# A change to a kernel

A Trainium2 kernel in raw Bass. Each change is traced through the code before it is run; then its result is given, and at the end why.

## The inputs

From the reference program:

~~~python
kernel_name = 'mk_gnn_preln_d1_gnn_r8_cac31f'
_drawn_inputs = setup_inputs
def setup_inputs(seed: int=0):
    np.random.seed(seed)
    _w = jnp.asarray
    def _rec_inputs():
        import jax
        import jax.numpy as jnp
        _gk = jax.random.key(seed)
        x = -0.0003713 + 1 * jax.random.normal(jax.random.fold_in(_gk, 1), (6250, 128), jnp.float32)
        _s = jax.random.randint(jax.random.fold_in(_gk, 2), (50000,), 0, 6250, jnp.int32)
        _d = jax.random.randint(jax.random.fold_in(_gk, 3), (50000,), 0, 6250, jnp.int32)
        _loop = jnp.arange(6250, dtype=jnp.int32)
        src = jnp.concatenate([_s, _d, _loop])
        dst = jnp.concatenate([_d, _s, _loop])
        _o = jnp.argsort(dst, stable=True)
        src = src[_o]
        dst = dst[_o]
        edge_type_8 = jax.random.randint(jax.random.fold_in(_gk, 12), (106250,), 0, 8, jnp.int32)
        return (x, src, dst, edge_type_8)
    x, src, dst, edge_type_8 = _rec_inputs()
    def _L0_gnn_setup():
        import jax, jax.numpy as jnp
        import numpy as np
        N_NODES = 12500
        N_EDGES = 75000
        DIM = 128
        NUM_RELS = 8
        key = jax.random.key(seed)
        k_x, k_ei, k_et, k_w, k_root = jax.random.split(key, 5)
        x = jax.random.normal(k_x, (N_NODES, DIM), dtype=jnp.float32)
        edge_index = jax.random.randint(k_ei, (2, N_EDGES), 0, N_NODES, dtype=jnp.int64)
        edge_type = jax.random.randint(k_et, (N_EDGES,), 0, NUM_RELS, dtype=jnp.int64)
        W = jax.random.normal(k_w, (NUM_RELS, DIM, DIM), dtype=jnp.float32) * 0.05
        W_root = jax.random.normal(k_root, (DIM, DIM), dtype=jnp.float32) * 0.05
        bias = jnp.zeros((DIM,), dtype=jnp.float32)
        return {'x': x, 'W': W, 'W_root': W_root, 'bias': bias, 'edge_index': edge_index, 'edge_type': edge_type}
    _L0_gnn_all = _L0_gnn_setup()
    _L0_gnn_in = {k: v for k, v in _L0_gnn_all.items() if k in ('W', 'W_root', 'bias')}
    del _L0_gnn_all
    return {'x': x, 'src': src, 'dst': dst, 'edge_type_8': edge_type_8, 'L0_gnn_W': _L0_gnn_in['W'], 'L0_gnn_W_root': _L0_gnn_in['W_root'], 'L0_gnn_bias': _L0_gnn_in['bias']}
def setup_inputs(seed=0):
    import zlib
    import numpy as np
    out = dict(_drawn_inputs(seed))
    spreads = {'L0_gnn_bias': (0.0, 0.1)}
    factors = {}
    for name, (base, spread) in spreads.items():
        noise = np.random.default_rng([zlib.crc32(name.encode()), seed]).standard_normal(out[name].shape)
        drawn = base * np.exp(spread * noise) if base else spread * noise
        out[name] = jnp.asarray(drawn.astype(out[name].dtype))
    for name, factor in factors.items():
        out[name] = (out[name] * factor).astype(out[name].dtype)
    return out
~~~

## The kernel

This version passes the check below. Parts that the changes do not touch are left out, as marked.

~~~python
from contextlib import ExitStack
from math import ceil, floor, sqrt
import numpy as np
import concourse.bass as bass
from concourse import mybir
P = 128
F = 128
R = 8
N = 6250
E = 106250
WHOLE = 48
SPARE = 5
RAW = P + SPARE
TILES = WHOLE + ceil((E - WHOLE * P) / RAW)
GT = 3
GROUPS = 5
IT = GT * GROUPS
BLK = 116
ITERS = ceil(TILES / IT)
BLOCKS = ceil(N / BLK)
LAG = 2
GALL = ceil(TILES / GT)
ENDG = (ITERS - 1) * GROUPS
TAILB = range(BLOCKS - LAG - 2, BLOCKS)
ENDB = TAILB[0]
ENDI = ITERS - 2
EARLY = ENDI * GROUPS
LASTN = N - (BLOCKS - 1) * BLK
LC = N // P
REST = N - P * LC
REST_CUTS = (0, REST // 16 * 16, REST)
NORM_CUTS = [0, 4] + list(range(10, 47, 6)) + [LC + 1]
NORM_STEPS = len(NORM_CUTS) - 1
# ... lines 34 to 40 stand in the diff
RG = RC // GT
CHUNKS = ceil(TILES / RC)
ROWS_L = TILES - (CHUNKS - 1) * RC
PAD_DST = N
PAD_TYPE = 31
EPS = 1e-5
NODES_PER_TILE = N * RAW / E
FLAT = 6.0
PLACES = 8
def start_of(t):
    return t * P if t <= WHOLE else WHOLE * P + (t - WHOLE) * RAW
def window(j):
    a, b = j * NODES_PER_TILE, (j + 1) * NODES_PER_TILE
# ... lines 54 to 60 left out
SPAN = RING * BLK
TRASH = ceil(BLOCKS * SEG / P) * P
INV_STEPS = 3
ADDS = R + 1
VW = F + 4
XG = 8
AHEAD = LAG + 3
FIRST = 2 * GROUPS
# ... lines 69 to 87 left out
assert XG * GT > IT and XG <= 2 * GROUPS and N < 1 << NODE_BITS and WHOLE >= XG * GT and RC % GT == 0 and ROWS_L % GT == 0
def rgcn(nc, x, src, dst, etype, w, w_root, bias, out):
    f32, bf16, i32 = mybir.dt.float32, mybir.dt.bfloat16, mybir.dt.int32
    ALU, ACT, AX = mybir.AluOpType, mybir.ActivationFunctionType, mybir.AxisListType
    table = nc.dram_tensor("h_table", [N, F], f32, kind="Internal").ap()
    sums = nc.dram_tensor("segment_sums", [TRASH + P, VW], f32, kind="Internal").ap()
    with ExitStack() as ctx:
        def sb(name, shape, dt=f32):
            return ctx.enter_context(nc.sbuf_tensor(name, shape, dt))
# ... lines 97 to 100 left out
        x_all = sb("x_all", [P, BLOCKS, F])
        h_all = sb("h_all", [P, BLOCKS, F])
# ... lines 103 to 138 left out
        base = sb("base", [P, max(CHUNKS * RG, ITERS * GROUPS)])
        near = sb("near", [P, ITERS * GROUPS])
        laps = sb("laps", [P, GALL])
        at_i = sb("at_i", [1, ITERS, PLACES], i32)
        hg = sb("hg", [P, 2 * IT, F])
        onehot = sb("onehot", [P, IT, OHW])
        loophot = sb("loophot", [GT * SLOTS, GROUPS, WIN], bf16)
# ... lines 146 to 150 left out
        h_own = sb("h_own", [P, F])
# ... lines 152 to 156 left out
        tail_term = sb("tail_term", [BLK, R, F])
        w_sb = sb("w_sb", [P, R, F])
        wr_sb = sb("wr_sb", [P, F])
        bias_sb = sb("bias_sb", [1, F])
# ... lines 161 to 170 left out
        dev = sb("dev", [P, ITERS * GROUPS])
        in_group = sb("in_group", [RC, GT])
        from_node = sb("from_node", [RC, 1])
        to_node = sb("to_node", [RC, 1])
        row_bad = sb("row_bad", [RC, 4, CHUNKS])
        row_ok = sb("row_ok", [RC, CHUNKS])
        row_gap = sb("row_gap", [RC, 4, CHUNKS])
        ext = sb("ext", [P, CHECKS])
        bad = sb("bad", [P, CHECKS])
        bad1 = sb("bad1", [P, 1])
        flag = sb("flag", [1, 1], i32)
        g_src = sb("g_src", [P, 1], i32)
        g_dst = sb("g_dst", [P, 1], i32)
        g_typ = sb("g_typ", [P, 1], i32)
# ... lines 185 to 201 stand in the diff
        zp = pb("zp", [P, 512])
        own_part = fin[:, 0, 0:R // 2 * BLK].rearrange("p (r n) -> p r n", r=R // 2)
        cntT = zp[0:BLK, P:P + R]
        cnt1 = zp[0:BLK, P + R:P + 2 * R]
        ownT = zp[:, 256:256 + BLK]
        src0_in, consts_in = sem("src0_in"), sem("consts_in")
        edges_in = [sem("src_in"), sem("dst_in"), sem("type_in")]
        x_in = [sem(f"x_in{c}") for c in range(NORM_STEPS)]
        pads, ident_made, iota_made, laps_made, low_made, rows_made = (
            sem("pads"), sem("ident_made"), sem("iota_made"), sem("laps_made"), sem("low_made"), sem("rows_made"))
        eps_made, ones_made, zeros_made, ring_cleared, top_made = (
            sem("eps_made"), sem("ones_made"), sem("zeros_made"), sem("ring_cleared"), sem("top_made"))
# ... lines 214 to 233 left out
        fold_done, summed, slot_clear = sem("fold_done"), sem("summed"), sem("slot_clear")
        own_T, own_sb, own_part_made, blk_made = sem("own_T"), sem("own_sb"), sem("own_part_made"), sem("blk_made")
        cnt_T, inv_step = sem("cnt_T"), sem("inv_step")
        z_low, z_root, z_high = sem("z_low"), sem("z_root"), sem("z_high")
        term_added, y_ready, stored = sem("term_added"), sem("y_ready"), sem("stored")
# ... lines 239 to 252 left out
        def static(i, value=0):
            return isinstance(i, int) and i == value
        def tiles_in(i, q):
            return GT if not isinstance(i, int) else max(0, min(GT, TILES - i * IT - q * GT))
        def block_of(i, lag):
            return i - lag if not isinstance(i, int) or 0 <= i - lag < BLOCKS else None
# ... lines 259 to 264 left out
        def from_x(i, q):
            return isinstance(i, int) and i * GROUPS + q < XG
# ... lines 267 to 271 left out
        def terms_before(b):
            return (ADDS - 1) * b
        def settled(eng):
            eng.sem_inc(passed, 1)
        def run_iterations(eng, iteration, end, before_loop=lambda: None):
# ... lines 277 to 279 left out
            for i in range(STATICS, ENDI):
# ... lines 281 to 292 left out
        tail_roots = acc_flat[0:BLK, 1536:1536 + len(TAILB) * F]
        tail_zs = [zp[0:BLK, k * F:(k + 1) * F] for k in range(len(TAILB))]
        tail_by_dve = [R // 2 if b == BLOCKS - 1 else R for b in TAILB]
        tail_cntT = [acc_flat[0:BLK, at:at + n * R].rearrange("p (b r) -> p b r", r=R) for at, n in ((2048, 2), (1536, 1), (2048, 1))]
        by_iteration = lambda v: v[:, 0:ITERS * GROUPS].rearrange("p (i q) -> p i q", q=GROUPS)
        heads_of = ident[0:RC, 0:RC].rearrange("p (g j) -> p g j", j=GT)
        @block.sync
        def _(sp):
            def rows_of(v, t, rows, chunks, w, step=RAW):
                ap = [[step, rows], [1, w]] if chunks is None else [[step, rows], [RC * step, chunks], [1, w]]
                return bass.AP(v.tensor, start_of(t), ap)
            def chunks(a, v):
                w, done = RAW + (a == 1), edges_in[a]
                sp.dma_start(e_rows_i[0:WHOLE, a, 0, 0:w], rows_of(v, 0, WHOLE, None, w, P)).then_inc(done, 16)
                sp.dma_start(e_rows_i[WHOLE:RC, a, 0, 0:w], rows_of(v, WHOLE, RC - WHOLE, None, w)).then_inc(done, 16)
                sp.dma_start(e_rows_i[:, a, 1:CHUNKS - 1, 0:w], rows_of(v, RC, RC, CHUNKS - 2, w)).then_inc(done, 16)
                sp.dma_start(e_rows_i[0:ROWS_L - 1, a, CHUNKS - 1, 0:w],
                             rows_of(v, RC * (CHUNKS - 1), ROWS_L - 1, None, w)).then_inc(done, 16)
                sp.dma_start(e_rows_i[ROWS_L - 1:ROWS_L, a, CHUNKS - 1, 0:EDGES_L],
                             rows_of(v, TILES - 1, 1, None, EDGES_L)).then_inc(done, 16)
# ... lines 313 to 341 left out
            for step, (dest, rows, done) in enumerate(((h_all, table, h_blocks_in), (x_all, x, x_blocks_in))):
                for c in range(LOADS):
# ... lines 344 to 346 left out
                    for a, e in zip(BLK_CUTS[:-1], BLK_CUTS[1:]):
                        sp.dma_start(dest[a:e, c * CH:c * CH + full, :], blocks[a:e, :, :]).then_inc(done, 16)
                sp.wait_ge(pads, 6)
                sp.dma_start(dest[0:LASTN, BLOCKS - 1, :], rows[(BLOCKS - 1) * BLK:N, :]).then_inc(done, 16)
# ... lines 351 to 360 left out
            with sp.If(general):
                sp.dma_start(sums.rearrange("(p a) c -> p a c", p=P),
                             zeros[:, 0:VW].unsqueeze(1).to_broadcast([P, (TRASH + P) // P, VW])).then_inc(g_zeroed, 16)
                def edges(t, n, before):
                    if before is not None:
# ... lines 366 to 374 left out
                def block_io(b, n, before):
                    if before is not None:
                        sp.wait_ge(g_stored, before)
                    sp.dma_start(g_s[0:n, :, :], sums[bass.ds(b * SEG, n * R), :]
                                 .rearrange("(n r) c -> n r c", r=R)).then_inc(g_sums_in, 16)
                    sp.dma_start(g_x[0:n, :], x[bass.ds(b * BLK, n), :]).then_inc(g_in, 16)
                    sp.wait_ge(g_y, b + 1)
                    sp.dma_start(out[bass.ds(b * BLK, n), :], g_out[0:n, :]).then_inc(g_stored, 16)
# ... lines 383 to 389 left out
        def _(pool):
# ... lines 391 to 411 left out
            for t in range(TILES):
# ... lines 413 to 422 left out
                nc.gpsimd.indirect_dma_start(
                    out=hg[:, slot_of(t), :], out_offset=None, in_=x if g < XG else table,
# ... lines 425 to 427 left out
            with pool.If(general):
# ... lines 429 to 435 left out
                with pool.Fori(0, RAW_TILES) as t:
                    pool.wait_ge(g_idx_ready, t + 1)
                    settled(pool)
                    nc.gpsimd.indirect_dma_start(
                        out=g_h[:, 0:F], out_offset=None, in_=table,
# ... lines 441 to 443 left out
                    nc.gpsimd.indirect_dma_start(
                        out=sums, out_offset=bass.IndirectOffsetOnAxis(ap=g_put[:, :], axis=0),
                        in_=g_v[:, :], in_offset=None, compute_op=ALU.add).then_inc(g_added, 16)
        @block.scalar
        def _(act):
# ... lines 449 to 499 left out
            def tile_h(q):
                act.wait_ge(t_norm_ready, q + 1)
                for t in range(q * GT, (q + 1) * GT):
                    nc.scalar.activation(hg[:, slot_of(t), :], hg[:, slot_of(t), :], ACT.Relu, bias=t_nmr[:, t:t + 1],
                                         scale=t_rstd[:, t:t + 1]).then_inc(t_h_ready, 1)
            def loop_onehot(g, q, wait_for=None):
                if wait_for is not None:
                    act.wait_ge(loop_key_ready, wait_for)
                if static(g):
                    act.wait_ge(iota_made, 1)
                    act.wait_ge(ones_made, 3)
                elif not isinstance(g, int) or g >= GROUPS:
                    act.wait_ge(group_summed, g - GROUPS + 1)
                if not static(g):
                    act.wait_ge(loophot_ready, g)
                nc.scalar.activation(loop_far[:, :], iota[0:GT * SLOTS, :], ACT.Abs,
                                     bias=loop_key[:, bass.ds(g, 1)], scale=-1.0).then_inc(loop_far_ready, 1)
                act.wait_ge(loop_far_ready, g + 1)
                nc.scalar.activation(loophot[:, q, :], loop_far[:, :], ACT.Relu,
                                     bias=ones[0:GT * SLOTS, 0:1], scale=-1.0).then_inc(loophot_ready, 1)
# ... lines 520 to 526 stand in the diff
            def clear(b, slot, a):
                if a:
                    act.wait_ge(cnt_T, b + 1)
                    act.wait_ge(own_part_made, 2 * b + 2)
                else:
                    act.wait_ge(blk_made, 2 * b + 2)
# ... lines 533 to 540 stand in the diff
                        if g + 1 < XG:
                            tile_deviations(g + 1)
                        tile_h(g)
                    if static(i) and q == 1:
                        for c in range(1, CHUNKS):
                            typed_offsets(c)
                    if static(i, 1) and q == 3:
                        clear_columns(2)
                    if static(g):
# ... lines 550 to 561 stand in the diff
                        act.wait_ge(tail_T, 1)
                        nc.scalar.activation(tail_hT[:, :, :].rearrange("p b n -> p (b n)"), tailT,
                                             ACT.Copy).then_inc(tail_hT_ready, 1)
                    if part_at(i, q, 3, 4) is not None:
                        keys_to_float(part_at(i, q, 3, 4))
            def tail_terms(b, inverses):
                k = b - ENDB
                act.wait_ge(tail_inv_step, INV_STEPS * inverses)
                if k:
                    act.wait_ge(tail_z, k)
                for half, z_done in ((0, z_low), (1, z_high))[:tail_by_dve[k] // (R // 2)]:
                    act.wait_ge(z_done, b + 1)
                    for r in range(half * (R // 2), (half + 1) * (R // 2)):
                        at = (r % (R // 2)) * F
                        last = nc.scalar.activation(tail_term[:, r, :], fin[0:BLK, half, at:at + F], ACT.Copy,
                                                    scale=tail_inv[:, k, r:r + 1])
                    last.then_inc(tail_terms_made, 1)
            def end():
                b0, b1, b2, b3 = TAILB
                loop_onehot(EARLY + 1, 1)
                loop_onehot(EARLY + 2, 2)
                tail_terms(b0, 1)
                loop_onehot(EARLY + 3, 3)
                tail_terms(b1, 1)
                loop_onehot(EARLY + 4, 4)
# ... lines 587 to 595 left out
            with act.If(general):
                def block_h(b, n):
                    if not static(b):
# ... lines 599 to 614 left out
        def _(dve):
# ... lines 616 to 639 left out
            def tile_moments(q):
                for t in range(q * GT, (q + 1) * GT):
                    dve.wait_ge(gathered[t], 16)
                    last = nc.vector.bn_stats(t_stats[:, t, :], hg[:, slot_of(t), :])
# ... lines 644 to 805 left out
            def windows_in_ring():
                dve.wait_ge(low_made, 1)
                dve.wait_ge(base_ready, 1)
                low_of = low[:, :].unsqueeze(2).to_broadcast([P, ITERS, GROUPS])
# ... lines 810 to 814 left out
                nc.vector.tensor_scalar(near[:, EARLY:], near[:, EARLY:], float(BLK), None, ALU.max).then_inc(near_step, 1)
# ... lines 816 to 820 left out
            def places():
                dve.wait_ge(laps_T, 1)
                for p0, p1 in ((2, GROUPS), (GROUPS, (ITERS - 1) * GROUPS), ((ITERS - 1) * GROUPS, GALL + 2)):
                    rows, cols = slice(p0 // GROUPS, (p1 - 1) // GROUPS + 1), slice(p0 % GROUPS, (p1 - 1) % GROUPS + 1)
# ... lines 825 to 832 left out
            def places_of(i, q0=0, q1=GROUPS):
# ... lines 834 to 836 left out
            def onehots(i, q, n, between):
                g = i * GROUPS + q
                if isinstance(g, int) and g in PART_GROUPS:
                    dve.wait_ge(key_ready, PART_GROUPS.index(g) + 1)
                    dve.wait_ge(loop_key_ready, PART_GROUPS.index(g) + 1)
                for j in range(n):
                    t = q * GT + j
                    a, e = WINDOWS[j]
                    nc.vector.tensor_scalar(onehot[:, t, 0:(e - a) * R].rearrange("p (r n) -> p r n", r=R), by_node[:, :, a:e],
                                            key_f[:, bass.ds(i * IT + t, 1)], None,
                                            ALU.is_equal).then_inc(onehot_ready, 1)
                    if between:
                        between.pop(0)()
            def add_group(g, q, place, cleared_slots=None):
                at = bass.ds(place, WINN)
                if cleared_slots is not None:
                    dve.wait_ge(slot_clear, cleared_slots)
                if not static(g):
                    dve.wait_ge(group_added, g)
                dve.wait_ge(group_summed, g + 1)
                nc.vector.tensor_tensor(ring[:, :, :, at], ring[:, :, :, at],
                                        acc[:, q, :, :].rearrange("p a (r n) -> p a r n", r=R),
                                        ALU.add).then_inc(group_added, 1)
            def finish_sums(b, groups):
                dve.wait_ge(group_added, groups)
                def fold():
                    k = b // RING
                    nc.vector.tensor_tensor(ring[:, :, :, 0:WINN], ring[:, :, :, 0:WINN], ring[:, :, :, SPAN:],
                                            ALU.add).then_inc(fold_done, 1)
                    dve.wait_ge(fold_done, 2 * k + 1)
                    if isinstance(b, int) and b + RING >= BLOCKS:
                        return
                    nc.vector.memset(ring[:, :, :, SPAN:], 0.0).then_inc(fold_done, 1)
                    dve.wait_ge(fold_done, 2 * k + 2)
                if not isinstance(b, int):
                    with dve.If((b % RING) == 0):
                        fold()
                elif b % RING == 0:
                    fold()
# ... lines 876 to 882 stand in the diff
                        dve.wait_ge(term_added, terms_before(b - 1) + R // 2 + 1)
                    if half == 1:
                        dve.wait_ge(blk_made, 2 * b + 1)
                    nc.vector.scalar_tensor_tensor(out=own_part, in0=ring[:, 1, rs, slot], scalar=LOOP_FLAG / 2,
                                                   in1=ownT.unsqueeze(1).to_broadcast([P, R // 2, BLK]),
                                                   op0=ALU.is_ge, op1=ALU.mult).then_inc(own_part_made, 1)
                    if not static(b):
                        dve.wait_ge(z_done, b)
                    dve.wait_ge(own_part_made, 2 * b + half + 1)
# ... lines 892 to 898 stand in the diff
                    dve.wait_ge(inv_step, INV_STEPS * b + 1)
                    nc.vector.scalar_tensor_tensor(out=cnt1, in0=cntT, scalar=1.0, in1=unflag[:, :],
                                                   op0=ALU.max, op1=ALU.add).then_inc(inv_step, 1)
                def inverse():
                    if not static(b):
                        dve.wait_ge(y_ready, b)
                    dve.wait_ge(inv_step, INV_STEPS * b + 2)
                    nc.vector.reciprocal(inv[:, :], cnt1).then_inc(inv_step, 1)
                return [without_flag, at_least_one, inverse]
            def add_terms(b, terms):
                x_b = x_all[0:BLK, bass.ds(b, 1), :].rearrange("p a f -> p (a f)")
                def term(k):
                    def step():
                        done = y_ready if k == ADDS - 1 else term_added
                        if k == 0:
                            if static(b):
                                dve.wait_ge(x_blocks_in, 16 * (LOADS * (len(BLK_CUTS) - 1) + 1))
                            dve.wait_ge(z_root, b + 1)
                            nc.vector.tensor_tensor(x_b, zp[0:BLK, 0:F], x_b, ALU.add).then_inc(done, 1)
                            return
                        r = k - 1
                        if r == 0:
                            dve.wait_ge(z_low, b + 1)
                            dve.wait_ge(inv_step, INV_STEPS * (b + 1))
                        if r == R // 2:
                            dve.wait_ge(z_high, b + 1)
                        dve.wait_ge(term_added, terms_before(b) + k)
                        at = (r % (R // 2)) * F
                        nc.vector.scalar_tensor_tensor(out=x_b, in0=fin[0:BLK, r // (R // 2), at:at + F],
                                                       scalar=inv[:, r:r + 1], in1=x_b,
                                                       op0=ALU.mult, op1=ALU.add).then_inc(done, 1)
                    return step
                return [term(k) for k in terms]
            def iteration(i):
                b, done = block_of(i, LAG), block_of(i, LAG + 1)
                at = None if static(i) else places_of(i)
# ... lines 935 to 949 stand in the diff
                        tile_scales(g + 1)
                    if static(i):
                        if q == 0:
                            windows_in_ring()
                        if q == 1:
                            places()
                            at = places_of(i, 2)
# ... lines 957 to 967 stand in the diff
                        loops_differ(part_at(i, q, 0, 2))
                    if part_at(i, q, 0, 4) is not None:
                        extremes(part_at(i, q, 0, 4))
                    if part_at(i, q, 1, 0) is not None:
                        ranks_and_words(part_at(i, q, 1, 0))
                    if part_at(i, q, 1, 2) is not None:
                        spare_into_hole(part_at(i, q, 1, 2), 0)
                    if part_at(i, q, 2, 0) is not None:
                        spare_into_hole(part_at(i, q, 2, 0), 1)
                    if part_at(i, q, 2, 2) is not None:
                        spare_into_hole(part_at(i, q, 2, 2), 2)
                    if part_at(i, q, 2, 4) is not None:
                        loop_tops(part_at(i, q, 2, 4))
                    if part_at(i, q, 3, 0) is not None:
                        spare_into_hole(part_at(i, q, 3, 0), 3)
                        spare_into_hole(part_at(i, q, 3, 0), 4)
                    if part_at(i, q, 3, 3) is not None:
                        split_words(part_at(i, q, 3, 3))
                    if part_at(i, q, 3, 4) is not None:
                        loop_keys(part_at(i, q, 3, 4))
                    if static(i, 2) and q == 0:
                        loops_differ(0)
                    if static(i, 2) and q == 4:
                        extremes(0)
                    if static(i, STATICS - 2) and q == 1:
                        row_gaps()
                    if static(i, STATICS - 2) and q == 2:
                        row_limits()
                    if static(i, STATICS - 1):
# ... lines 997 to 1032 left out
            PLACE_LIMITS = ((dev[:, 0:GALL], ALU.max, LIVE * BLK - WINN + 0.5), (dev[:, 0:GALL], ALU.min, -0.5),
                            (dev[:, EARLY:GALL], ALU.min, BLK - 0.5), (base[:, 0:1], ALU.max, 0.5))
# ... lines 1035 to 1057 left out
            def in_turn(steps):
                for step in steps:
                    step()
            def make_last_half(b, half):
                slot = slice((b % RING) * BLK, (b % RING) * BLK + BLK)
                h_b = tail_hT[:, b - ENDB, :].unsqueeze(1).to_broadcast([P, R // 2, BLK])
                rs = slice(half * (R // 2), (half + 1) * (R // 2))
                if half == 0:
                    dve.wait_ge(summed, b + 1)
                    if b == ENDB:
                        dve.wait_ge(tail_hT_ready, 1)
                dve.wait_ge((z_low, z_high)[half], b)
                nc.vector.scalar_tensor_tensor(out=blk[:, rs, :], in0=ring[:, 1, rs, slot], scalar=LOOP_FLAG / 2, in1=h_b,
                                               op0=ALU.is_ge, op1=ALU.mult).then_inc(own_part_made, 1)
                dve.wait_ge(own_part_made, 2 * b + half + 1)
                nc.vector.tensor_tensor(blk[:, rs, :], ring[:, 0, rs, slot], blk[:, rs, :], ALU.add).then_inc(blk_made, 1)
# ... lines 1074 to 1076 left out
            def last_inverses(k, b, n):
                at = slice(b - ENDB, b - ENDB + n)
# ... lines 1079 to 1081 left out
                dve.wait_ge(tail_inv_step, INV_STEPS * k + 1)
                nc.vector.scalar_tensor_tensor(out=tail_cnt1[:, at, :], in0=tail_cntT[k], scalar=1.0, in1=tail_unflag[:, at, :],
                                               op0=ALU.max, op1=ALU.add).then_inc(tail_inv_step, 1)
                dve.wait_ge(tail_inv_step, INV_STEPS * k + 2)
                nc.vector.reciprocal(tail_inv[:, at, :], tail_cnt1[:, at, :]).then_inc(tail_inv_step, 1)
                dve.wait_ge(tail_inv_step, INV_STEPS * (k + 1))
            def add_last_terms(b):
                k = b - ENDB
# ... lines 1090 to 1092 left out
                    dve.wait_ge(z_high, b + 1)
                for j, r in enumerate(range(tail_by_dve[k], R)):
                    if j:
                        dve.wait_ge(term_added, terms_before(ENDB) + j)
                    at = (r % (R // 2)) * F
                    nc.vector.scalar_tensor_tensor(out=x_all[0:BLK, b, :], in0=fin[0:BLK, r // (R // 2), at:at + F],
                                                   scalar=tail_inv[:, k, r:r + 1], in1=x_all[0:BLK, b, :],
                                                   op0=ALU.mult, op1=ALU.add).then_inc(term_added, 1)
                if tail_by_dve[k] < R:
                    dve.wait_ge(term_added, terms_before(ENDB) + R - tail_by_dve[k])
                dve.wait_ge(tail_z, k + 1)
                nc.vector.tensor_tensor(x_all[0:BLK, b, :], tail_zs[k], x_all[0:BLK, b, :], ALU.add).then_inc(y_ready, 1)
            def end():
# ... lines 1106 to 1120 stand in the diff
                onehots(ENDI, 3, GT, [])
                add_group(EARLY + 1, 1, at[3])
                add_last_terms(b0)
                onehots(ENDI, 4, GT, [])
                add_group(EARLY + 2, 2, at[4])
                add_last_terms(b1)
                for q in range(2):
                    onehots(ITERS - 1, q, GT, [])
                add_group(EARLY + 3, 3, at_last[0])
                dve.wait_ge(bad_sum, 1)
                nc.vector.tensor_scalar(flag[:, :], badT, 1.0, None, ALU.min).then_inc(flag_ready, 1)
                add_group(EARLY + 4, 4, at_last[1])
                finish_sums(b2, ENDG)
                make_last_block(b2)
                last_inverses(1, b2, 1)
                add_group(ENDG, 0, at_last[2])
                add_group(ENDG + 1, 1, at_last[3])
# ... lines 1138 to 1146 left out
            with dve.If(general):
# ... lines 1148 to 1151 left out
                chained(nc.vector.memset(g_h[:, F:VW], 0.0), 1)
                chained(nc.vector.memset(g_h[:, F:F + 1], 1.0), 2)
                dve.wait_ge(g_const, 3)
                TILE_STEPS = 6
                def edge_tile(t):
                    s0 = 2 + t * TILE_STEPS
                    if not static(t):
# ... lines 1159 to 1170 left out
                    nc.vector.tensor_scalar(g_key[:, :], ones[:, :], key, None, ALU.mult).then_inc(g_keys, 1)
                    dve.wait_ge(g_spread, t + 1)
                    nc.vector.tensor_scalar(g_eq[:, :], fin[:, 0, 0:P], key, None, ALU.is_equal).then_inc(g_eq_ready, 1)
                    dve.wait_ge(g_eq_ready, t + 1)
                    chained(nc.vector.tensor_tensor(g_before[:, :], g_eq[:, :], g_low[:, :], ALU.mult), s0 + 2)
                    chained(nc.vector.tensor_reduce(g_col[:, 0:1], g_before[:, :], AX.X, ALU.add), s0 + 3)
# ... lines 1177 to 1185 left out
                    nc.vector.tensor_copy(g_v[:, :], fin[:, 1, 0:VW]).then_inc(g_put_ready, 1)
# ... lines 1187 to 1190 left out
                def block_means(b, n, first_step):
# ... lines 1192 to 1194 left out
                    chained(nc.vector.tensor_scalar(g_c[0:n, :], g_s[0:n, :, F], 1.0, None, ALU.max), first_step + 1)
                    chained(nc.vector.reciprocal(g_c[0:n, :], g_c[0:n, :]), first_step + 2)
                    for r in range(R):
                        last = nc.vector.tensor_scalar(g_s[0:n, r, 0:F], g_s[0:n, r, 0:F], g_c[0:n, r:r + 1], None, ALU.mult)
# ... lines 1199 to 1201 left out
                    nc.vector.tensor_tensor(g_out[0:n, :], zp[0:n, 0:F], g_x[0:n, :], ALU.add).then_inc(g_y, 1)
# ... lines 1203 to 1207 left out
        def _(pe):
# ... lines 1209 to 1242 left out
            def sums_of(i, q, n):
                g = i * GROUPS + q
                if not static(i):
                    pe.wait_ge(group_added, g - GROUPS + 1)
                both = acc[:, q, :, :].rearrange("p a (r n) -> p a r n", r=R)
                for j in range(n):
# ... lines 1249 to 1252 left out
                    slot = slot_of(i * IT + t)
                    if from_x(i, q):
                        pe.wait_ge(t_h_ready, i * IT + t + 1)
                    else:
                        pe.wait_ge(gathered[slot], 16 * uses_to(i * IT + t))
                    nc.tensor.matmul(both[:, 0, :, a:e], hg[:, slot, :], hot.rearrange("p (r n) -> p r n", r=R),
                                     start=(j == 0), stop=(j == n - 1), skip_group_check=True)
                    halves = hot.bitcast(bf16).rearrange("p (r n h) -> p r n h", r=R, h=2)[:, :, :, 1]
                    nc.tensor.matmul(both[:, 1, :, a:e], ones_bf[:, :], halves,
                                     start=False, stop=False, skip_group_check=True)
                pe.wait_ge(loophot_ready, g + 1)
                nc.tensor.matmul(acc[:, q, 1, :], flags_bf[:, :], loophot[:, q, :],
                                 start=False, stop=True, skip_group_check=True).then_inc(group_summed, 1)
# ... lines 1266 to 1283 stand in the diff
                for r in range(r0, r1):
# ... lines 1285 to 1297 stand in the diff
                for q in range(GROUPS):
                    n = tiles_in(i, q)
                    if part_at(i, q, 3, 3) is not None:
                        pe.wait_ge(words_sb, part_at(i, q, 3, 3) + 1)
                    if part_at(i, q, 4, 0) is not None:
                        pe.wait_ge(loop_key_ready, part_at(i, q, 4, 0) + 1)
                    if static(i, STATICS - 2) and q == 3:
                        pe.wait_ge(tail_hT_ready, 1)
                    if static(i, STATICS - 1) and q == 3:
                        pe.wait_ge(tail_root_added, 1)
                    if n:
                        sums_of(i, q, n)
                    if static(i) and q == 0:
                        count_laps()
                    if static(i, 2) and q == 0:
# ... lines 1313 to 1329 stand in the diff
                        tail_products()
                    if part_at(i, q, 3, 1) is not None:
                        pe.wait_ge(group_added, i * GROUPS + q - 2)
                        word_transposes(part_at(i, q, 3, 1))
                    if part_at(i, q, 3, 3) is not None:
                        pe.wait_ge(group_added, i * GROUPS + q - 2)
                        loop_transposes(part_at(i, q, 3, 3))
            def check_sum():
                pe.wait_ge(loop_key_ready, len(PARTS))
            def tail_transposes():
                pe.wait_ge(group_added, (STATICS - 2) * GROUPS - 1)
                for k, b in enumerate(TAILB):
                    last = nc.tensor.transpose(tailT[:, k * BLK:(k + 1) * BLK], h_all[0:BLK, b, :], ident[0:BLK, 0:BLK])
                last.then_inc(tail_T, 1)
            def tail_products():
                pe.wait_ge(group_added, (STATICS - 1) * GROUPS - 1)
                for k, b in enumerate(TAILB):
                    to = tail_roots[:, k * F:(k + 1) * F]
# ... lines 1348 to 1350 left out
            def tail_counts(k, b, n):
                pe.wait_ge(summed, b + n)
                for j in range(n):
                    at = ((b + j) % RING) * BLK
# ... lines 1355 to 1357 left out
            def last_relations(b):
                k = b - ENDB
                for half, z_done in ((0, z_low), (1, z_high)):
# ... lines 1361 to 1365 left out
                    for r in range(half * (R // 2), (half + 1) * (R // 2)):
                        at = (r % (R // 2)) * F
                        last = nc.tensor.matmul(fin[0:BLK, half, at:at + F], blk[:, r, :], w_sb[:, r, :], start=True, stop=True)
                    last.then_inc(z_done, 1)
            def add_up(b):
                k = b - ENDB
                pe.wait_ge(y_ready, b)
                for half in range(tail_by_dve[k] // (R // 2)):
                    pe.wait_ge(tail_terms_made, 2 * k + half + 1)
                    for r in range(half * (R // 2), (half + 1) * (R // 2)):
                        last = nc.tensor.matmul(tail_zs[k], ident[0:BLK, 0:BLK], tail_term[:, r, :],
                                                start=(r == 0), stop=(r == tail_by_dve[k] - 1))
# ... lines 1378 to 1385 stand in the diff
                sums_of(ENDI, 1, GT)
                last_relations(b0)
                sums_of(ENDI, 2, GT)
                add_up(b0)
                last_relations(b1)
                sums_of(ENDI, 3, GT)
                add_up(b1)
                pe.wait_ge(tail_inv_step, 2)
                sums_of(ENDI, 4, GT)
                pe.wait_ge(bad_ready, 1)
                pe.wait_ge(group_added, EARLY + 3)
                nc.tensor.matmul(badT, bad1[:, :], ones[:, 0:1], start=True, stop=True).then_inc(bad_sum, 1)
# ... lines 1398 to 1408 left out
            with pe.If(general):
                with pe.Fori(0, RAW_TILES) as t:
                    pe.wait_ge(g_keys, t + 1)
                    nc.tensor.matmul(fin[:, 0, 0:P], g_key[:, :], ident[:, :], start=True, stop=True).then_inc(g_spread, 1)
                    pe.wait_ge(g_eq_ready, t + 1)
                    pe.wait_ge(g_gathered, 16 * (t + 1))
                    nc.tensor.matmul(fin[:, 1, 0:VW], g_eq[:, :], g_h[:, :], start=True, stop=True).then_inc(g_summed, 1)
                def block_out(b, n):
# ... lines 1417 to 1419 left out
                    for r in range(R):
                        at = (r % (R // 2)) * BLK
                        last = nc.tensor.transpose(fin[:, r // (R // 2), at:at + n], g_s[0:n, r, 0:F], ident[0:n, 0:n])
# ... lines 1423 to 1425 left out
                    for r in range(R):
                        nc.tensor.matmul(zp[0:n, 0:F], blk[:, r, 0:n], w_sb[:, r, :], start=(r == 0), stop=False)
# ... lines 1428 to 1432 left out
def kernel(**inputs):
# ... lines 1434 to 1441 left out
    out = nc.dram_tensor("out_0", (N, F), mybir.dt.float32, kind="ExternalOutput").ap()
# ... lines 1443 to 1445 left out
~~~

## The check

Each version is built for the chip and then run in the instruction-level simulator with its race detector on. The run must end, and the outputs must be finite and agree with the reference within bounds. A version can fail by a data race, a semaphore race, a deadlock, NaN or inf, wrong values, a read of memory that it has not written, or a refusal by the build. The simulator fills memory that was never written with NaN and refuses most reads of bytes that still belong to an earlier tile. The race detector takes semaphore waits and drains, with what follows from them, as order. Queue order serves between TensorE's matmuls and transposes, except in the row-tile case below; on another engine it does not order a compute instruction's write after an earlier compute instruction's read, whatever the distance. It also counts as data races, when nothing orders them, two engines on one PSUM bank and 32-partition quadrant, reads included; two matmuls from different row tiles of one tiling mode into one bank and quadrant; and two Pool instructions in which different Q7 cores both read or both write the same 16 partitions, the cores being counted from each operand's start partition. A wait on an engine's compute instruction covers its earlier compute instructions. Most reads of SBUF or PSUM bytes last written under another tensor's name are refused, padding included.

## Change 1, to the kernel above

~~~diff
--- before.py
+++ after.py
@@ -34,7 +34,7 @@
 LOADS = 6
 CH = BLOCKS // LOADS
 BLK_CUTS = (0, BLK // 16 * 16, BLK)
-RING = 5
+RING = 6
 LIVE = 4
 SEG = BLK * R
 RC = 126
@@ -185,17 +185,14 @@
         g_seg = sb("g_seg", [P, 1])
         g_idx = sb("g_idx", [P, 1], i32)
         g_put = sb("g_put", [P, 1], i32)
-        g_x = sb("g_x", [P, F])
-        g_out = sb("g_out", [P, F])
         g_h = sb("g_h", [P, VW])
-        g_v = sb("g_v", [P, VW])
-        g_key = sb("g_key", [P, P])
-        g_eq = sb("g_eq", [P, P])
         g_low = sb("g_low", [P, P])
-        g_before = sb("g_before", [P, P])
         g_col = sb("g_col", [P, 3])
         g_row = sb("g_row", [P, 1])
-        g_s = hg[:, :, :].rearrange("p s f -> p (s f)")[:, 0:R * VW].rearrange("p (r v) -> p r v", r=R)
+        hg_flat = hg[:, :, :].rearrange("p s f -> p (s f)")
+        g_s = hg_flat[:, 0:R * VW].rearrange("p (r v) -> p r v", r=R)
+        g_x, g_out, g_key, g_eq, g_before = (hg_flat[:, R * VW + k * P:R * VW + (k + 1) * P] for k in range(5))
+        g_v = hg_flat[:, R * VW + 5 * P:R * VW + 5 * P + VW]
         g_c = sb("g_c", [P, R])
         acc = pb("acc", [P, GROUPS, 2, 256])
         fin = pb("fin", [P, 2, 512])
@@ -520,7 +517,7 @@
             def own_to_sbuf(b):
                 if not static(b):
                     act.wait_ge(z_root, b)
-                act.wait_ge(own_part_made, 2 * b + 2)
+                act.wait_ge(own_T, b + 1)
                 nc.scalar.activation(hT[:, :], ownT, ACT.Copy).then_inc(own_sb, 1)
             def ring_slot(b):
                 return bass.ds((b % RING) * BLK, BLK)
@@ -533,8 +530,7 @@
                 nc.scalar.activation(ring[:, a, :, slot], zeros[:, :].rearrange("p (r n) -> p r n", r=R),
                                      ACT.Copy).then_inc(slot_clear, 1)
             def iteration(i):
-                b = block_of(i, LAG)
-                slot = ring_slot(b) if b is not None else None
+                b, done = block_of(i, LAG), block_of(i, LAG + 1)
                 for q in range(GROUPS):
                     g = i * GROUPS + q
                     if from_x(i, q):
@@ -550,12 +546,11 @@
                         loop_onehot(g, q, 1)
                     part_wait = PART_GROUPS.index(g + 1) + 1 if isinstance(g, int) and g + 1 in PART_GROUPS else None
                     loop_onehot(g + 1, (q + 1) % GROUPS, part_wait)
-                    if b is not None:
-                        if q == 3:
-                            own_to_sbuf(b)
-                        if q == 4:
-                            clear(b, slot, 1)
-                            clear(b, slot, 0)
+                    if b is not None and q == (2 if static(b) else 1):
+                        own_to_sbuf(b)
+                    if done is not None and q == 2:
+                        clear(done, ring_slot(done), 0)
+                        clear(done, ring_slot(done), 1)
                     if part_at(i, q, 3, 2) is not None:
                         words_to_sbuf(part_at(i, q, 3, 2))
                     if static(i, STATICS - 2) and q == 2:
@@ -876,7 +871,7 @@
                 dve.sem_inc(summed, 1)
             def make_block(b):
                 slot = bass.ds((b % RING) * BLK, BLK)
-                dve.wait_ge(own_T, b + 1)
+                dve.wait_ge(own_sb, b + 1)
                 for half, z_done in ((0, z_low), (1, z_high)):
                     rs = slice(half * (R // 2), (half + 1) * (R // 2))
                     if half == 0 and not static(b):
@@ -892,7 +887,8 @@
                     nc.vector.tensor_tensor(blk[:, rs, :], ring[:, 0, rs, slot], own_part, ALU.add).then_inc(blk_made, 1)
             def inverse_counts(b):
                 def without_flag():
-                    dve.wait_ge(cnt_T, b + 1)
+                    dve.wait_ge(z_root, b + 1)
+                    dve.wait_ge(own_sb, min(b + 2, ENDB))
                     nc.vector.tensor_scalar(unflag[:, :], cntT, LOOP_FLAG / 2, 1.0 - LOOP_FLAG, ALU.is_ge,
                                             ALU.mult).then_inc(inv_step, 1)
                 def at_least_one():
@@ -935,15 +931,14 @@
                 for q in range(GROUPS):
                     g = i * GROUPS + q
                     between = []
-                    if done is not None:
-                        if q >= 2:
-                            between = add_terms(done, range((q - 2) * 3, (q - 1) * 3))
+                    if q == 1 and done is not None and not static(done):
+                        between = add_terms(done - 1, range(R // 2 + 1, ADDS))
+                    if q == 4 and done is not None:
+                        between = inverse_counts(done) + add_terms(done, range(0, R // 2 + 1))
                     if tiles_in(i, q):
                         onehots(i, q, tiles_in(i, q), between)
                     for step in between:
                         step()
-                    if q == 0 and done is not None:
-                        in_turn(inverse_counts(done))
                     if isinstance(g, int) and g + 2 < XG:
                         tile_moments(g + 2)
                     if isinstance(g, int) and g + 1 < XG:
@@ -957,11 +952,11 @@
                     if static(i, 2) and q == 2:
                         dve.wait_ge(ring_cleared, 6)
                     if not isinstance(g, int) or g >= 2:
-                        add_group(g - 2, (q - 2) % GROUPS, at[q], 2 * (done + 1) if q == 2 and done is not None else None)
+                        add_group(g - 2, (q - 2) % GROUPS, at[q], 2 * done if q == 2 and done is not None and not static(done) else None)
                     if q == 1 and b is not None:
                         finish_sums(b, min(i * GROUPS, GALL) if isinstance(i, int) else i * GROUPS)
-                    if q == 3 and b is not None:
-                        make_block(b)
+                    if q == 0 and done is not None:
+                        make_block(done)
                     if part_at(i, q, 0, 0) is not None:
                         run_ends(part_at(i, q, 0, 0))
                     if part_at(i, q, 0, 2) is not None:
@@ -1106,15 +1101,17 @@
                 b0, b1, b2, b3 = TAILB
                 at, at_last = places_of(ENDI), places_of(ITERS - 1, 0, GALL + 2 - (ITERS - 1) * GROUPS)
                 onehots(ENDI, 0, GT, [])
-                in_turn(inverse_counts(b0 - 1))
                 add_group(EARLY - 2, 3, at[0])
-                onehots(ENDI, 1, GT, add_terms(b0 - 1, range(0, 3)))
+                make_block(b0 - 1)
+                high = add_terms(b0 - 2, range(R // 2 + 1, ADDS))
+                onehots(ENDI, 1, GT, high)
+                in_turn(high)
                 add_group(EARLY - 1, 4, at[1])
                 finish_sums(b0, EARLY)
                 finish_sums(b1, EARLY)
-                in_turn(add_terms(b0 - 1, range(3, ADDS)))
+                in_turn(inverse_counts(b0 - 1) + add_terms(b0 - 1, range(0, ADDS)))
                 make_last_block(b0)
-                add_group(EARLY, 0, at[2], 2 * b0)
+                add_group(EARLY, 0, at[2], 2 * (b0 - 1))
                 onehots(ENDI, 2, GT, [])
                 last_inverses(0, b0, 2)
                 make_last_block(b1)
@@ -1266,18 +1263,15 @@
             def own_transpose(b):
                 if static(b):
                     pe.wait_ge(h_blocks_in, 16 * (LOADS * (len(BLK_CUTS) - 1) + 1))
-                if not static(b):
-                    pe.wait_ge(term_added, terms_before(b - 1) + 1)
                 nc.tensor.transpose(ownT, h_all[0:BLK, b, :], ident[0:BLK, 0:BLK]).then_inc(own_T, 1)
             def count_transposes(b):
                 at = (b % RING) * BLK
-                pe.wait_ge(summed, b + 1)
-                pe.wait_ge(own_sb, b + 1)
+                pe.wait_ge(own_part_made, 2 * b + 2)
                 for r in range(R):
                     last = nc.tensor.transpose(cntT[:, r:r + 1], ring[0:1, 1, r, at:at + BLK], ident[0:1, 0:1])
                 last.then_inc(cnt_T, 1)
             def relations(b, r0, r1, done):
-                if r0 == 0 and done is None:
+                if r0 == 0:
                     pe.wait_ge(blk_made, 2 * b + 2)
                 if not static(b) and r0 == R // 2:
                     pe.wait_ge(y_ready, b)
@@ -1285,13 +1279,12 @@
                     at = (r % (R // 2)) * F
                     last = nc.tensor.matmul(fin[0:BLK, r // (R // 2), at:at + F], blk[:, r, :], w_sb[:, r, :],
                                             start=True, stop=True)
-                if done is not None:
-                    last.then_inc(done, 1)
+                last.then_inc(done, 1)
             def root(n, first_one):
                 nc.tensor.matmul(zp[0:n, 0:F], hT[:, 0:n], wr_sb[:, :], start=first_one, stop=False)
                 return nc.tensor.matmul(zp[0:n, 0:F], ones[0:1, 0:n], bias_sb[:, :], start=False, stop=True)
             def root_of(b):
-                pe.wait_ge(inv_step, INV_STEPS * (b + 1))
+                pe.wait_ge(own_sb, b + 1)
                 root(BLK, True).then_inc(z_root, 1)
             def iteration(i):
                 b, done = block_of(i, LAG), block_of(i, LAG + 1)
@@ -1313,17 +1306,14 @@
                         pe.wait_ge(at_ready, 1)
                         pe.wait_ge(consts_in, 48)
                     if q == 0 and done is not None:
-                        relations(done, R // 2 - 1, R // 2, z_low)
+                        count_transposes(done)
+                        own_transpose(b)
                         root_of(done)
+                        relations(done, 0, R // 2, z_low)
                     if q == 1 and done is not None:
                         relations(done, R // 2, R, z_high)
-                    if b is not None:
-                        if q == 2:
-                            own_transpose(b)
-                        if q == 3:
-                            count_transposes(b)
-                        if q == 4:
-                            relations(b, 0, R // 2 - 1, None)
+                    if q == 2 and b is not None and static(b):
+                        own_transpose(b)
                     if static(i, STATICS - 2) and q == 1:
                         tail_transposes()
                     if static(i, STATICS - 1) and q == 1:
@@ -1378,8 +1368,9 @@
                 last.then_inc(tail_z, 1)
             def end():
                 b0, b1, b2, b3 = TAILB
-                relations(b0 - 1, R // 2 - 1, R // 2, z_low)
+                count_transposes(b0 - 1)
                 root_of(b0 - 1)
+                relations(b0 - 1, 0, R // 2, z_low)
                 relations(b0 - 1, R // 2, R, z_high)
                 sums_of(ENDI, 0, GT)
                 tail_counts(0, b0, 2)
~~~

### Trace

1. Hunks in order.
- RING goes from 5 to 6, so SPAN = 696 and every `% RING` slot, fold and place moves.
- `g_x`, `g_out`, `g_key`, `g_eq`, `g_before`, `g_v` become slices of `hg`.
- ACT `own_to_sbuf` waits `own_T` instead of `own_part_made`.
- ACT iteration: `own_to_sbuf(b)` moves to q 1 (q 2 for b = 0); the clears work on `done` at q 2.
- DVE `make_block` waits `own_sb`; `without_flag` waits `z_root` and `own_sb`.
- DVE iteration: high terms of `done - 1` at q 1, inverses and low terms of `done` at q 4, `make_block(done)` at q 0, slot wait `2 * done`.
- DVE `end`: matching order, slot wait `2 * (b0 - 1)`.
- PE: `own_transpose` loses a wait, `count_transposes` waits `own_part_made`, `relations` is split 0–4 and 4–8, `root_of` waits `own_sb`; loop and `end` are reordered.

2. Constants. TILES = 48 + 753 = 801, ITERS = 54, BLOCKS = 54, ENDI = 52, EARLY = 260, ENDB = 50. The last loop trip i = 51 has b = 49 and done = 48. `for i in range(STATICS, ENDI)` gives Python integers, so `min(b + 2, ENDB)` compares plain numbers. The body in lines 281–292 is left out.

3. Scratch in `hg`. It has 30 * 128 = 3840 floats per partition. g_s takes 0:1056, the five slices 1056:1696, g_v 1696:1828. They are disjoint, in range, and under hg's own name. Each is written in the general branch before it is read there: `g_key` by `tensor_scalar`, `g_eq` by `is_equal`, `g_before` by the multiply, `g_v` by `tensor_copy`, `g_x` by DMA. The DVE part begins after the tail sums, which need all hg reads finished. Some entry waits of that branch are left out.

4. Space. The printed ring indexing implies 2 * 8 rows; one slot adds 16 * 116 * 4 = 7424 bytes, and the removals free 5 * 512 + 528 = 3088. Net growth is 4336 bytes per partition. Several sizes are left out (`ring`, `blk`, OHW, WINN), so the total cannot be formed.

5. Ring reuse. At iteration i, `finish_sums(i - 2, 5i)` closes block i-2, and groups from 5i may land in blocks i-1 to i+2 (LIVE = 4). Does block i+2 meet an uncleared slot? With six slots it shares with i-4 = done-1. `add_group` at q 2 waits slot_clear >= 2 * done, which covers blocks 0 to done-1. At i = 3 blocks 2..5 use slots never used before, and no slot wait is given; `ring_cleared, 6` was waited at i = 2. At i = 4 block 6 takes slot 0 and the wait is 2, met by clearing block 0 at i = 3. At i = 51 the wait is 96. In `end` it is 98; ACT makes two increments for each of blocks 0..48, which is 98. The count is met exactly.

6. Folds. They occur at b = 0, 6, ..., 48 with k = b // 6, so waits 2k+1 and 2k+2 stay consecutive. At b = 48, 48 + 6 >= 54 returns before the clear. Blocks 48..53 occupy slots 0..5 and no later fold reads the margin, so the stale margin is harmless. Tail blocks 50..53 use slots 2..5. How `clear_columns` cuts the larger ring, and the place arithmetic, are left out.

7. Is a slot cleared too early? `clear(done, …, 0)` waits blk_made >= 2 * done + 2, after both adds read half 0 of the ring. `clear(done, …, 1)` waits cnt_T and own_part_made, after PE and DVE read half 1. Both readers are covered.

8. The zp bank holds root, cntT, cnt1 and ownT, so all its accesses on three engines must be ordered. Take i = 10, b = 8, done = 7.
 DVE q 0: `make_block(7)` waits own_sb >= 8, so ACT's read of ownT for block 7 is over; that read itself followed z_root >= 7 and own_T >= 8.
 PE q 0: `count_transposes(7)` waits own_part_made >= 16, so both DVE reads of ownT, and every earlier DVE zp access (inverses and root term of block 6 at the previous q 4), are over. Then come `own_transpose(8)` and `root_of(7)` on the same queue.
 ACT q 1: `own_to_sbuf(8)` waits z_root >= 8, behind all three PE writes.
 DVE q 4: `without_flag` waits z_root >= 8 and own_sb >= 9, so PE and ACT have left the bank.
 PE returns to it only behind own_part_made >= 18. The cycle closes with no pair left free.

9. The dropped term_added wait in `own_transpose`: it kept PE off the bank while DVE read the root term. The own_part_made wait just before it on the PE queue now covers DVE's latest earlier read of the bank, up to the root term of block b-2; the root term of block b-1 now comes after `root_of(b-1)`. For b = 0 the transpose sits at i = 2, q 2, with `h_blocks_in` waited, before any block read.

10. hT: `own_to_sbuf(8)` overwrites hT after z_root >= 8, when root 7 has read it. `root_of(7)` needs own_sb >= 8, and the next write of hT cannot start before its own z_root. The value is block 7's.

11. fin banks. `own_part` in bank 0 waits term_added >= 8(b-1)+5: terms 0..4 of the earlier block, run at the previous q 4. PE refills bank 0 only after blk_made >= 2b+2. Bank 1 is refilled behind y_ready >= b, given by term 8 of block b-1 at q 1. `blk` halves are rewritten behind z_low >= b and z_high >= b. Every bank crossing carries a semaphore.

12. `inv`, `unflag`, `cnt1` on DVE. `inverse` waits y_ready >= b, after the high terms of b-1 read `inv`. `unflag`'s old reader was waited for by inv_step 3(b-1)+2, and `cnt1`'s by inv_step 3b in the low terms. These write-after-read pairs do not rest on queue order.

13. Could the new order deadlock? DVE q 0 needs group_summed 5i-1 (earlier PE work), own_sb from ACT's previous trip, and z_high from PE's previous q 1. PE q 0 then needs DVE q 0 only. ACT q 1 issues `loop_onehot` before waiting z_root, so PE's `sums_of(i, 2)` has its loophot. PE q 1 needs y_ready >= done, which DVE gives at q 1 before its add_group. DVE q 4 needs PE q 0 and ACT q 1. Nothing points backwards. At done = 0, `not static(done)` skips block -1.

14. `end`. DVE `make_block(49)` waits own_sb >= 50, supplied at i = 51. PE `count_transposes(49)` and `root_of(49)` follow it. PE's high relations wait y_ready >= 49; DVE runs `high` for block 48, three steps popped inside `onehots` and the fourth by `in_turn`, on the same list. `inverse_counts(49)` waits min(51, 50) = 50, which is the final own_sb; a bare 51 would never come. Terms of 49 then give y_ready 50, needed by `add_up(50)` before it writes zp. `make_last_block` finds z_low and z_high at 50.

15. Weighing. The control flow, counts and bank ownership agree on first, middle and last trips. The riskiest new access is PE's `own_transpose(b)` with its wait removed; `pe.wait_ge(own_part_made, 2 * b + 2)` in `count_transposes` closes it, with `dve.wait_ge(own_sb, b + 1)` behind it. What remains open is the space total and hidden lines that depend on RING. The forecast is a pass.

Verdict before the run: it passes the check (chance of passing: 84 in 100).

### Result

The version passed the check. It also gave the right result on a Trainium2 chip.

## Why change 1 passed

A near version failed with a data race:

~~~text
PsumBankConflict: PSUM bank conflict (core 0): DVE READ(zp) and the earlier PE WRITE(zp) both use PSUM bank 7, partitions 0-31, and nothing orders them: the earlier instruction is PE instruction #2805 and engine DVE is only synchronized with PE instructions through #2804.
Prior Instruction I-15882 :  PE Matmult wait:S[own_sb]>=50 out=[dt.float32@zp_set:[[512, 116], [1, 128]]] in=[dt.float32@wr_sb_set:[[128, 128], [1, 128]], dt.float32@hT_set:[[116, 128], [1, 116]]] start_tensor_calc=True stop_tensor_calc=False tile_size=(128, 128) tile_position=(0, 0) 
[cut]
~~~

From that version to this one:

~~~diff
--- before.py
+++ after.py
@@ -888,5 +888,5 @@
             def inverse_counts(b):
                 def without_flag():
-                    dve.wait_ge(cnt_T, b + 1)
+                    dve.wait_ge(z_root, b + 1)
                     dve.wait_ge(own_sb, min(b + 2, ENDB))
                     nc.vector.tensor_scalar(unflag[:, :], cntT, LOOP_FLAG / 2, 1.0 - LOOP_FLAG, ALU.is_ge,
~~~

The place most easily broken is DVE's read of `cntT` in `without_flag`. `cntT`, `cnt1`, `ownT` and the root product all lie in `zp`, one PSUM bank.

PE writes it in `count_transposes`, in the loop also in `own_transpose`, and then in `root_of`. The near version waited `cnt_T, b + 1`, which covers only the count transposes. In the loop `own_sb, b + 2` hid this, because `own_to_sbuf(b + 1)` itself waits `z_root >= b + 1`. In `end`, b = 49 and `min(b + 2, ENDB)` gives 50 instead of 51. That value was reached before `root_of(49)` began, since that root itself waits `own_sb` >= 50.

The message fits: the unordered PE instruction #2805 is a matmul of `wr_sb` and `hT` into `zp`, behind `S[own_sb]>=50`, while DVE reaches only #2804, likely the last count transpose. The DVE reader is cut off, likely the `unflag` instruction.

Now `dve.wait_ge(z_root, b + 1)` waits for the bias matmul, the last of the root; by the check's rule that covers the root matmul and transposes before it.

The deciding rule, one bank and quadrant for two engines, comes from the check and the message. The Trainium skill's PSUM page reports it as a real collision on trn2. The near version on a chip: not run.

The trace in hindsight. Step 8 decided it: it placed `without_flag` behind "z_root >= 8 and own_sb >= 9" and saw all of `zp` as one bank.

Step 14 worked out "min(51, 50) = 50" but did not draw the consequence: `own_sb` then says nothing about `root_of(49)`, and `z_root` >= 50 alone orders the read. Step 15 named `own_transpose(b)` as riskiest, not this place.

Step 13 is false in "PE q 0 then needs DVE q 0 only": PE there also waits `loophot_ready, g + 1` and `own_sb, b + 1` from ACT, and `gathered[slot]`. Those come from earlier work, so the conclusion stands.

The pass settles the space total of step 4, the `RING`-dependent lines of step 6 and the loop body of step 2, all left out.

To carry over. When a wait is capped for the last trip, check on that trip which PSUM accesses the capped value no longer orders. Make the reader wait for the last write that the other engine issues into that bank and quadrant without itself waiting for the reader, not just for the write whose data it reads.
